# A change to a kernel

A Trainium2 kernel in raw Bass. Each change is traced through the code before it is run; then its result is given, and at the end why.

## The inputs

From the reference program:

~~~python
kernel_name = 'mk_metaformer_d1_conv_nchw256_r2_adef15'
~~~

The reference program's inputs, by name, type and shape:

~~~text
x: float32 [16, 128, 32, 32]
L0_conv_W_qkv: float32 [384, 128]
L0_conv_W_out: float32 [128, 128]
L0_conv_b_out: float32 [128]
L0_conv_g_norm: float32 [128]
L0_conv_g_out: float32 [128]
L0_ffn_gate_w: float32 [128, 8]
L0_ffn_gate_b: float32 [8]
L0_ffn_W1: float32 [8, 128, 256]
L0_ffn_b1: float32 [8, 256]
L0_ffn_W2: float32 [8, 256, 128]
L0_ffn_b2: float32 [8, 128]
~~~

## The kernel

This version passes the check below. Parts that the changes do not touch are left out, as marked.

~~~python
from contextlib import ExitStack
import concourse.bass as bass
from concourse import mybir
ALU = mybir.AluOpType
ACT = mybir.ActivationFunctionType
X_AXIS = mybir.AxisListType.X
F32 = mybir.dt.float32
F32R = mybir.dt.float32r
P = 128
BATCH, CH, TOK = 16, 128, 1024
TILES = TOK // P
HALF = TOK // 2
HT = HALF // P
HEADS, HEAD_DIM = 4, 32
EXPERTS, HIDDEN = 8, 256
# ... lines 16 to 40 stand in the diff
        self.index = pair * 2 + parity
    def plus(self, n):
        return Image(self.pair + (self.parity + n) // 2, (self.parity + n) % 2)
def wait(eng, sem, value):
    if not isinstance(value, int) or value > 0:
        eng.wait_ge(sem, value)
def build(nc, x, w_qkv, w_out, b_out, g_norm, g_out, gate_w, gate_b, w1, b1, w2, b2, out):
# ... lines 48 to 52 left out
    with ExitStack() as ctx:
        def sb(name, shape, dt=F32):
            return ctx.enter_context(nc.sbuf_tensor(name, shape, dt))
        def sem(name):
            return ctx.enter_context(nc.semaphore(name))
        hidden_ps = ctx.enter_context(nc.psum_tensor("hidden_ps", [P, HB, HALF], F32))
        y_ps = ctx.enter_context(nc.psum_tensor("y_ps", [P, 2, HALF], F32))
        ab = ctx.enter_context(nc.psum_tensor("ab", [P, 2, HALF], F32))
# ... lines 61 to 68 left out
        g_out_bc = sb("g_out_bc", [P, P])
        b_out_bc = sb("b_out_bc", [P, P])
        gate_b_bc = sb("gate_b_bc", [P, EXPERTS])
        gate_w_sb = sb("gate_w_sb", [P, EXPERTS])
        w_mean = sb("w_mean", [P, 3])
# ... lines 74 to 76 left out
        wqkv_h = sb("wqkv_h", [P, 3 * P], F32R)
        wqkv_l = sb("wqkv_l", [P, 3 * P], F32R)
        w_out_t = sb("w_out_t", [P, P])
        b1_t = sb("b1_t", [P, EXPERTS * KT])
# ... lines 81 to 86 left out
        xh = sb("xh", [P, TOK], F32R)
        xl = sb("xl", [P, TOK], F32R)
        x_tok = sb("x_tok", [P, 2, TILES, CH])
        bn1 = sb("bn1", [P, TILES, 6])
        st1 = sb("st1", [P, 5, TILES])
        r1 = sb("r1", [P, TILES])
        qkv = sb("qkv", [P, TILES, 3 * P])
        q_stat = sb("q_stat", [P, 3, TILES * HEADS])
        k_part = sb("k_part", [P, P])
        k_max = sb("k_max", [P, 1])
# ... lines 97 to 99 left out
        mix = sb("mix", [P, 2, P])
        q_ch = sb("q_ch", [P, 2, TOK])
        square = sb("square", [P, 2, HALF])
        ss = sb("ss", [P, 2, TILES])
        r_rms = sb("r_rms", [P, TILES])
        x1_tok = sb("x1_tok", [P, TILES, CH])
        bn2 = sb("bn2", [P, TILES, 6])
        st2 = sb("st2", [P, 6, TILES])
        r2 = sb("r2", [P, TILES])
        xf_tok = sb("xf_tok", [P, TILES, CH])
        x1_ch = sb("x1_ch", [P, 2, TOK])
        xf_ch = sb("xf_ch", [P, TOK])
        xfh = sb("xfh", [P, 2, TOK], F32R)
        xfl = sb("xfl", [P, 2, TOK], F32R)
        gate = sb("gate", [P, 6, TILES, EXPERTS])
        gate_stat = sb("gate_stat", [P, 7, TILES])
# ... lines 116 to 122 stand in the diff
        wqkv_c = cw[:, 0, 1, 0:3 * P].rearrange("p (j c) -> p j c", j=3)
        w1_raw = cw[:, 1, 0:4, :].rearrange("p a n -> p (a n)")
        w2_raw = cw[:, 1, 4:8, :].rearrange("p a n -> p (a n)")
        s_load_qkv, s_load_small, s_load_experts = sem("load_qkv"), sem("load_small"), sem("load_experts")
        s_const, s_ident = sem("const_done"), sem("ident_done")
        s_wqkv, s_wtr, s_wready = sem("wqkv_centered"), sem("weights_transposed"), sem("weights_ready")
# ... lines 129 to 131 left out
        s_x_tr = sem("x_transposed")
        s_x_tok = sem("x_tok_done")
        s_st1 = sem("stats1_step")
        s_r1 = sem("r1_done")
        s_qkv_mm, s_qkv = sem("qkv_product"), sem("qkv_scaled")
        s_q_max, s_k_part = sem("q_max"), sem("k_part_max")
        s_q_sub, s_k_sub = sem("q_shifted"), sem("k_shifted")
        s_kt_mm, s_k_max, s_kb_mm = sem("k_max_transposed"), sem("k_max_step"), sem("k_max_spread")
        s_exp = sem("exp_done")
        s_q_sum, s_q_norm = sem("q_sum_step"), sem("q_normalised")
        s_c_mm, s_ctx, s_m_mm, s_mix = sem("context"), sem("context_step"), sem("mix_product"), sem("mix_done")
        s_q_tr, s_q_ch = sem("q_transposed"), sem("q_ch_done")
        s_fin, s_square, s_ss = sem("attention_out"), sem("square_done"), sem("square_sum")
        s_rms, s_y, s_x1 = sem("rms_step"), sem("normed_out"), sem("x1_done")
        s_st2, s_r2, s_xf = sem("stats2_step"), sem("r2_done"), sem("xf_done")
        s_o_tr, s_x1_ch = sem("x1_transposed"), sem("x1_ch_done")
        s_g_tr, s_xf_ch = sem("xf_transposed"), sem("xf_ch_done")
        s_xf_split = sem("xf_split")
# ... lines 150 to 156 stand in the diff
        WREADY = 7
        POOL_CONSTS = 4 + EXPERTS
        CREDIT, STORE_CREDIT = 4, 16
        READ_OUT = {"F0": (s_y, 2, 1), "F1": (s_y, 2, 2), "X0": (s_x_tok, 2, 1), "X1": (s_x_tok, 2, 2),
                    "O0": (s_x1_ch, 2, 1), "O1": (s_x1_ch, 2, 2), "G0": (s_xf_ch, 2, 1), "G1": (s_xf_ch, 2, 2),
                    "L": (s_gate, GATE, 1), "KT": (s_k_max, 2, 1), "KB": (s_k_sub, 1, 1), "W": (s_cw_rows, 1, 1),
# ... lines 163 to 178 stand in the diff
            with eng.Fori(0, BATCH // 2 - 1) as pair:
                for parity in range(2):
# ... lines 181 to 316 left out
        def _(act):
            act.dma_start(w_out_raw[:, :], w_out).then_inc(s_load_small, 16)
            act.dma_start(b1_raw[:, :], b1.rearrange("e (k p) -> (e k) p", p=P)).then_inc(s_load_small, 16)
            act.dma_start(b2_raw[:, :], b2).then_inc(s_load_small, 16)
            act.dma_start(g_out_bc[:, :], g_out.partition_broadcast(P)).then_inc(s_load_small, 16)
# ... lines 322 to 397 stand in the diff
            for i in range(HEADS):
                rows = slice(i * HEAD_DIM, (i + 1) * HEAD_DIM)
                for j in range(HEADS):
                    dve.memset(head_mask[rows, j * HEAD_DIM:(j + 1) * HEAD_DIM],
                               float(HEAD_DIM) ** -0.5 if i == j else 0.0)
            dve.memset(cw_tok[:, 1, :, :], 0.0)
            dve.memset(w_mean[:, 0:1], 0.0).then_inc(s_weighted, CREDIT)
            dve.wait_ge(s_weighted, CREDIT)
            dve.wait_ge(s_const, POOL_CONSTS)
            dve.wait_ge(s_ident, 2)
            dve.wait_ge(s_load_qkv, 32)
            dve.tensor_tensor(wqkv_c, wqkv_raw, g_norm_bc[:, :].unsqueeze(1).broadcast_to((P, 3, P)),
                              ALU.mult).then_inc(s_wqkv, 1)
            dve.wait_ge(s_wqkv, 1)
            dve.tensor_reduce(w_mean[:, :], wqkv_c, X_AXIS, ALU.add).then_inc(s_wqkv, 1)
# ... lines 413 to 429 left out
            def split_experts():
# ... lines 431 to 435 left out
                dve.tensor_tensor(w1l[:, :, :].rearrange("p e n -> p (e n)"), w1_raw, w1f.bitcast(F32),
                                  ALU.subtract).then_inc(s_wsplit, 1)
# ... lines 438 to 445 stand in the diff
                h, e = u // EXPERTS, u % EXPERTS
                if e % 4 == 0:
                    dve.wait_ge(s_cw_in[h][e // 4], b.index * 16 + 16)
                dve.wait_ge(s_added, b.index * UNITS + u + 1 - WB + CREDIT)
                dve.wait_ge(s_down, b.index * UNITS + u + 1)
# ... lines 451 to 513 stand in the diff
                    dve.wait_ge(s_st2, base + k)
                mean_e, m2_e, mean_o, m2_o = (bn2[:, :, k] for k in (1, 2, 4, 5))
                then(dve.tensor_tensor(st2[:, 0, :], mean_e, mean_o, ALU.subtract), 2)
                then(dve.tensor_tensor(st2[:, 4, :], mean_e, mean_o, ALU.add), 3)
                then(dve.tensor_tensor(st2[:, 1, :], m2_e, m2_o, ALU.add), 4)
                dve.tensor_scalar(st2[:, 5, :], st2[:, 4, :], 0.5, None, ALU.mult)
                dve.tensor_scalar(st2[:, 1, :], st2[:, 1, :], 1.0 / CH, LN_T_EPS, ALU.mult, ALU.add).then_inc(s_st2, 1)
                then(dve.scalar_tensor_tensor(out=st2[:, 2, :], in0=st2[:, 0, :], scalar=0.25, in1=st2[:, 0, :],
                                              op0=ALU.mult, op1=ALU.mult), 6)
                dve.tensor_tensor(st2[:, 3, :], st2[:, 1, :], st2[:, 2, :], ALU.add).then_inc(s_st2, 1)
            def stats1(base):
# ... lines 525 to 530 left out
                dve.tensor_scalar(st1[:, 3, :], st1[:, 1, :], 1.0 / CH, RMS_EPS * LN_C_EPS / CH, ALU.mult, ALU.add)
                then(dve.scalar_tensor_tensor(out=st1[:, 2, :], in0=st1[:, 0, :], scalar=0.25, in1=st1[:, 0, :],
# ... lines 533 to 575 stand in the diff
                    dve.wait_ge(s_x_tok, n * 2 + h + 1)
                    if h == 0:
# ... lines 578 to 603 stand in the diff
                if s == DVE_SLOT["k_max"]:
                    dve.wait_ge(s_kt_mm, n + 1)
                    dve.tensor_reduce(k_max[:, :], ab[:, BANK_OF["KT"], 0:P], X_AXIS, ALU.max).then_inc(s_k_max, 1)
                    dve.wait_ge(s_k_max, n * 2 + 1)
                    dve.tensor_scalar(k_diag[:, :], ident[:, :], k_max[:, 0:1], None, ALU.mult).then_inc(s_k_max, 1)
# ... lines 609 to 611 left out
                    dve.tensor_tensor(k, k, ab[:, BANK_OF["KB"], 0:P].unsqueeze(1).broadcast_to((P, TILES, P)),
                                      ALU.subtract).then_inc(s_k_sub, 1)
# ... lines 614 to 620 left out
                if s == DVE_SLOT["ctx"]:
                    dve.wait_ge(s_c_mm, n + 1)
                    wait(dve, s_m_mm, n)
                    wait(dve, s_mix, n)
                    dve.tensor_tensor(ctx_t[:, :], ab[:, BANK_OF["C"], 0:P], head_mask[:, :], ALU.mult).then_inc(s_ctx, 1)
# ... lines 626 to 631 stand in the diff
                                             op1=ALU.add).then_inc(s_mix, 1)
            run(dve, body)
        @block.tensor
        def _(pe):
            def parts(out_ap, lhs, rhs, start, stop):
                (lh, ll), (rh, rl) = lhs, rhs
                pe.matmul(out_ap, lh, rh, start=start, stop=False)
                pe.matmul(out_ap, ll, rh, start=False, stop=False)
                return pe.matmul(out_ap, lh, rl, start=False, stop=stop)
            def up(b, s):
# ... lines 642 to 647 stand in the diff
                      (xfh[:, b.parity, cols], xfl[:, b.parity, cols]), True, True).then_inc(s_up, 1)
            def down(b, s):
                u, e, k = s // KT, s // KT % EXPERTS, s % KT
                if k == 0:
# ... lines 652 to 658 stand in the diff
            pe.wait_ge(s_ident, 2)
            pe.wait_ge(s_const, POOL_CONSTS)
            for j in range(3):
                last = pe.transpose(ab[:, 0, j * P:(j + 1) * P], wqkv_raw[:, j, :], ident[:, :])
            last.then_inc(s_wtr, 1)
# ... lines 664 to 666 left out
            pe.transpose(ab[:, 1, P:P + n], b1_raw[:, :], ident[0:n, 0:n])
            pe.transpose(ab[:, 1, P + n:P + n + EXPERTS], b2_raw[:, :],
# ... lines 669 to 691 stand in the diff
                                                 mix[:, a2.parity, :], start=True, stop=True)
                            last.then_inc(s_fin, 1)
                        for h in [h for h in range(2) if s == PE_SLOT[f"O{h}"]]:
                            if h == 0:
                                pe.wait_ge(s_x1, n + 1)
                            turn(f"O{h}", lambda k: x1_tok[:, h * HT + k, :], s_o_tr)
                        for h in [h for h in range(2) if s == PE_SLOT[f"G{h}"]]:
                            if h == 0:
                                pe.wait_ge(s_xf, n + 1)
# ... lines 701 to 714 stand in the diff
                        for h in [h for h in range(2) if s == PE_SLOT[f"X{h}"]]:
                            if h == 0:
                                pe.wait_ge(s_x_in[a1.parity], a1.pair * 16 + 16)
                            turn(f"X{h}", lambda k: x_sb[:, a1.parity, (h * HT + k) * P:(h * HT + k + 1) * P],
                                 s_x_tr)
# ... lines 720 to 729 stand in the diff
                        if s == PE_SLOT["KB"]:
                            pe.wait_ge(s_k_max, n * 2 + 2)
                            pe.matmul(claim("KB")[:, 0:P], ones[:, :], k_diag[:, :], start=True,
                                      stop=True).then_inc(s_kb_mm, 1)
                        if s == PE_SLOT["C"]:
                            pe.wait_ge(s_exp, n * 2 + 2)
                            bank = claim("C")
# ... lines 737 to 743 left out
                        if s == PE_SLOT["M"]:
                            pe.wait_ge(s_ctx, n * 2 + 1)
                            pe.matmul(claim("M")[:, 0:P], ctx_t[:, :], w_out_t[:, :], start=True,
                                      stop=True).then_inc(s_m_mm, 1)
                        for h in [h for h in range(2) if s == PE_SLOT[f"T{h}"]]:
# ... lines 749 to 760 stand in the diff
                        up(a2, s)
            run(pe, body)
# ... lines 763 to 783 left out
~~~

## The check

Each version is built for the chip and then run in the instruction-level simulator with its race detector on. The run must end, and the outputs must be finite and agree with the reference within bounds. A version can fail by a data race, a semaphore race, a deadlock, NaN or inf, wrong values, a read of memory that it has not written, or a refusal by the build. The simulator fills memory that was never written with NaN and refuses most reads of bytes that still belong to an earlier tile.

## Change 1, to the kernel above

~~~diff
--- before.py
+++ after.py
@@ -16,25 +16,28 @@
 KT = HIDDEN // P
 SLOTS = 2 * EXPERTS * KT
 UNITS = 2 * EXPERTS
-AHEAD = 3
+AHEAD = 4
+LOW_AHEAD = 3
 WB = 4
 HB = 4
+GB = 8
+PICKS = 2
 LN_C_EPS, LN_T_EPS, RMS_EPS = 1e-6, 1e-5, 1e-12
 PE_SLOT = {"F0": 0, "F1": 1, "X0": 7, "X1": 8, "O0": 9, "O1": 10, "G0": 12, "G1": 13, "Q0": 14, "Q1": 14,
            "Q2": 15, "Q3": 15, "Q4": 16, "Q5": 16, "Q6": 17, "Q7": 17, "L": 18, "KT": 20, "KB": 22, "W": 25,
-           "C": 26, "T0": 27, "M": 28, "T1": 28}
+           "C": 26, "M": 27, "T0": 28, "T1": 28}
 ACT_SLOT = {"square0": 1, "square1": 2, "x_tok0": 8, "x_tok1": 9, "x1_ch0": 10, "x1_ch1": 11, "xf_ch0": 13,
             "xf_ch1": 14, "exp": 23, "cw_rows": 26, "q_ch0": 28, "q_ch1": 29}
-DVE_SLOT = {"ss0": 2, "ss1": 3, "norm0": 5, "norm1": 6, "bn2_0": 8, "bn2_1": 9, "bn1_0": 10, "xf": 11, "bn1_1": 12,
+BANK_OF = {"F0": 0, "F1": 1, "X0": 0, "X1": 1, "O0": 0, "O1": 1, "G0": 0, "G1": 1, "Q0": 0, "Q1": 1, "Q2": 0, "Q3": 1, "Q4": 0, "Q5": 1, "Q6": 0, "Q7": 1, "L": 0, "KT": 1, "KB": 0, "W": 1, "C": 0, "M": 1, "T0": 0, "T1": 1}
+DVE_SLOT = {"ss0": 2, "ss1": 3, "norm0": 5, "norm1": 6, "bn2_0": 8, "bn2_1": 9, "stats2": 9, "bn1_0": 10, "xf0": 11, "xf1": 11, "bn1_1": 12, "stats1": 12,
             "qkv0": 14, "qkv1": 14, "qkv2": 15, "qkv3": 15, "qkv4": 16, "qkv5": 16, "qkv6": 17, "qkv7": 17,
-            "scores": 18, "q_max": 19, "k_part": 20, "k_max": 21, "k_shift": 22, "pick0": 24, "q_sum": 25,
-            "pick1": 24, "pick2": 24, "ctx": 27, "mix": 29}
+            "scores": 18, "q_max": 19, "k_part": 20, "k_max": 21, "k_shift": 22, "pick": 24, "q_sum": 25,
+            "ctx": 27, "mix": 29}
 POOL_SLOT = {"rms": 3, "x_high": 5, "x_low": 6, "x1": 7, "r2": 10, "r1": 12, "xf_high": 14, "xf_low": 15,
              "q_shift": 20, "q_norm": 25}
+STAGE_1 = ("X0", "X1", "Q0", "Q1", "Q2", "Q3", "Q4", "Q5", "Q6", "Q7", "KT", "KB", "C", "M", "T0", "T1")
 STAGE_2 = ("F0", "F1", "O0", "O1", "G0", "G1", "L", "W")
-BANK_USES = [(name, n % 2, 2 if name in STAGE_2 else 1) for n, name in enumerate(
-    sorted(PE_SLOT, key=lambda name: (PE_SLOT[name], name not in STAGE_2, list(PE_SLOT).index(name))))]
-BANK_OF = {name: bank for name, bank, _ in BANK_USES}
+BANK_ORDER = sorted(STAGE_2 + STAGE_1, key=lambda name: PE_SLOT[name])
 class Image:
     def __init__(self, pair, parity):
         self.pair, self.parity = pair, parity
@@ -116,7 +119,8 @@
         cw_tok = sb("cw_tok", [P, 2, EXPERTS, TILES])
         cw_rows = sb("cw_rows", [EXPERTS * TILES, P])
         cw = sb("cw", [P, 2, EXPERTS, HALF])
-        gh = sb("gh", [P, HB, HALF], F32R)
+        gelu = sb("gelu", [P, HB, HALF])
+        gh = sb("gh", [P, GB, HALF], F32R)
         gl = sb("gl", [P, HB, HALF], F32R)
         weighted = sb("weighted", [P, WB, HALF])
         wqkv_raw = cw[:, 0, 0, 0:3 * P].rearrange("p (j c) -> p j c", j=3)
@@ -150,7 +154,7 @@
         s_lg_mm, s_gate, s_gate_exp = sem("logits"), sem("gate_step"), sem("gate_exp")
         s_cw_mm, s_cw_rows, s_scratch = sem("cw_transposed"), sem("cw_rows_done"), sem("cw_in_dram")
         s_cw_in = [[sem(f"cw_in{h}{q}") for q in range(2)] for h in range(2)]
-        s_up, s_gelu, s_hi, s_lo = sem("up_done"), sem("gelu_done"), sem("high_done"), sem("low_done")
+        s_up, s_gelu, s_lo = sem("up_done"), sem("gelu_done"), sem("low_done")
         s_down, s_weighted, s_added = sem("down_done"), sem("weighted_done"), sem("added_done")
         s_out = [[sem(f"stored{p}{h}") for h in range(2)] for p in range(2)]
         ST1, ST2, GATE = 5, 7, 19
@@ -163,16 +167,21 @@
                     "C": (s_ctx, 2, 2), "T0": (s_q_ch, 2, 1), "M": (s_mix, 1, 1), "T1": (s_q_ch, 2, 2)}
         READ_OUT.update({f"Q{t}": (s_qkv, TILES, t + 1) for t in range(TILES)})
         def last_read_of(name, a1, a2):
-            order = [n for n, bank, _ in BANK_USES if bank == BANK_OF[name]]
-            stage = {n: st for n, _, st in BANK_USES}
-            image = {1: a1, 2: a2}
+            def stage(n):
+                return 2 if n in STAGE_2 else 1
+            order = [n for n in BANK_ORDER if BANK_OF[n] == BANK_OF[name]]
+            image = {1: None if a1 is None else a1.index, 2: None if a2 is None else a2.index}
+            before = {1: (BATCH if a1 is None else a1.index) - 1, 2: -1 if a2 is None else a2.index - 1}
             for n in reversed(order[:order.index(name)]):
-                if image[stage[n]] is not None:
+                if image[stage(n)] is not None:
                     s, per, k = READ_OUT[n]
-                    return s, image[stage[n]].index * per + k
-            s, per, k = READ_OUT[order[-1]]
-            before = (a1.index if a1 is not None else BATCH) - 1
-            return s, before * per + k
+                    return s, image[stage(n)] * per + k
+            for n in reversed(order):
+                index = before[stage(n)]
+                if not isinstance(index, int) or index >= 0:
+                    s, per, k = READ_OUT[n]
+                    return s, index * per + k
+            return None, 0
         def run(eng, body):
             body(None, Image(0, 0), None)
             body(None, Image(0, 1), Image(0, 0))
@@ -322,76 +331,76 @@
             act.dma_start(b_out_bc[:, :], b_out.partition_broadcast(P)).then_inc(s_load_small, 16)
             act.dma_start(gate_b_bc[:, :], gate_b.partition_broadcast(P)).then_inc(s_load_small, 16)
             act.dma_start(gate_w_sb[:, :], gate_w).then_inc(s_load_small, 16)
-            def gelu(b, s):
+            def gelu_high(b, s):
                 act.wait_ge(s_up, b.index * SLOTS + s + 1)
-                bank = hidden_ps[:, s % HB, :]
-                act.activation(bank, bank, ACT.Gelu, bias=b1_t[:, s % UNITS:s % UNITS + 1]).then_inc(s_gelu, 1)
-            def high(b, s):
-                act.wait_ge(s_gelu, b.index * SLOTS + s + 1)
-                act.activation(gh[:, s % HB, :], hidden_ps[:, s % HB, :], ACT.Copy).then_inc(s_hi, 1)
+                act.activation(gh[:, s % GB, :], hidden_ps[:, s % HB, :], ACT.Gelu, bias=b1_t[:, s % UNITS:s % UNITS + 1])
+            def gelu_full(b, s):
+                wait(act, s_lo, b.index * SLOTS + s + 1 - HB)
+                act.activation(gelu[:, s % HB, :], hidden_ps[:, s % HB, :], ACT.Gelu,
+                               bias=b1_t[:, s % UNITS:s % UNITS + 1]).then_inc(s_gelu, 1)
             def body(b, a1, a2):
-                for s in range(SLOTS):
-                    if a2 is not None:
-                        n = a2.index
-                        for h in [h for h in range(2) if s == ACT_SLOT[f"square{h}"]]:
-                            act.wait_ge(s_fin, n * 2 + h + 1)
-                            act.activation(square[:, h, :], ab[:, BANK_OF[f"F{h}"], :], ACT.Square).then_inc(s_square, 1)
-                        for h in [h for h in range(2) if s == ACT_SLOT[f"x1_ch{h}"]]:
-                            if h == 0:
-                                for k in range(2):
-                                    act.wait_ge(s_out[a2.parity][k], a2.pair * 16 + STORE_CREDIT)
-                            act.wait_ge(s_o_tr, n * 2 + h + 1)
-                            act.activation(x1_ch[:, a2.parity, h * HALF:(h + 1) * HALF],
-                                           ab[:, BANK_OF[f"O{h}"], :], ACT.Copy).then_inc(s_x1_ch, 1)
-                        for h in [h for h in range(2) if s == ACT_SLOT[f"xf_ch{h}"]]:
-                            act.wait_ge(s_g_tr, n * 2 + h + 1)
-                            if h == 0:
-                                wait(act, s_xf_split, n * 2)
-                                wait(act, s_lg_mm, n)
-                            act.activation(xf_ch[:, h * HALF:(h + 1) * HALF], ab[:, BANK_OF[f"G{h}"], :], ACT.Copy).then_inc(s_xf_ch, 1)
-                        if s == ACT_SLOT["exp"]:
-                            act.wait_ge(s_gate, n * GATE + 3)
-                            act.activation(gate[:, 1, :, :], gate[:, 0, :, :], ACT.Exp).then_inc(s_gate_exp, 1)
-                        if s == ACT_SLOT["cw_rows"]:
-                            wait(act, s_scratch, n * 16)
-                            act.wait_ge(s_cw_mm, n + 1)
-                            act.activation(cw_rows[:, :], ab[0:EXPERTS * TILES, BANK_OF["W"], 0:P],
-                                           ACT.Copy).then_inc(s_cw_rows, 1)
-                    if a1 is not None:
-                        n = a1.index
-                        for h in [h for h in range(2) if s == ACT_SLOT[f"x_tok{h}"]]:
-                            if h == 0:
-                                wait(act, s_x1, n - 1)
-                            act.wait_ge(s_x_tr, n * 2 + h + 1)
-                            act.activation(x_tok[:, a1.parity, h * HT:(h + 1) * HT, :].rearrange("p t c -> p (t c)"),
-                                           ab[:, BANK_OF[f"X{h}"], :], ACT.Copy).then_inc(s_x_tok, 1)
-                        if s == ACT_SLOT["exp"]:
-                            for sem_sub, j in ((s_q_sub, 0), (s_k_sub, 1)):
-                                act.wait_ge(sem_sub, n + 1)
-                                part = qkv[:, :, j * P:(j + 1) * P]
-                                act.activation(part, part, ACT.Exp).then_inc(s_exp, 1)
-                        for h in [h for h in range(2) if s == ACT_SLOT[f"q_ch{h}"]]:
-                            act.wait_ge(s_q_tr, n * 2 + h + 1)
-                            if h == 0:
-                                wait(act, s_fin, (n - 1) * 2)
-                            act.activation(q_ch[:, a1.parity, h * HALF:(h + 1) * HALF], ab[:, BANK_OF[f"T{h}"], :],
-                                           ACT.Copy).then_inc(s_q_ch, 1)
-                    if b is not None:
-                        if s + AHEAD < SLOTS:
-                            gelu(b, s + AHEAD)
-                        elif a2 is not None:
-                            gelu(a2, s + AHEAD - SLOTS)
-                        if s + AHEAD - 1 < SLOTS:
-                            high(b, s + AHEAD - 1)
-                        elif a2 is not None:
-                            high(a2, s + AHEAD - 1 - SLOTS)
+                for slot in range(SLOTS):
+                    def of_slot(part):
+                        if b is not None:
+                            if slot + AHEAD < SLOTS:
+                                part(b, slot + AHEAD)
+                            elif a2 is not None:
+                                part(a2, slot + AHEAD - SLOTS)
+                    steps(slot, a1, a2)
+                    of_slot(gelu_high)
+                    steps(slot + 0.5, a1, a2)
+                    of_slot(gelu_full)
                 if b is None and a2 is not None:
                     act.wait_ge(s_wready, WREADY)
-                    gelu(a2, 0)
-                    gelu(a2, 1)
-                    high(a2, 0)
-                    gelu(a2, 2)
-                    high(a2, 1)
+                    for s in range(AHEAD):
+                        gelu_high(a2, s)
+                        gelu_full(a2, s)
+            def steps(s, a1, a2):
+                if a2 is not None:
+                    n = a2.index
+                    for h in [h for h in range(2) if s == ACT_SLOT[f"square{h}"]]:
+                        act.wait_ge(s_fin, n * 2 + h + 1)
+                        act.activation(square[:, h, :], ab[:, BANK_OF[f"F{h}"], :], ACT.Square).then_inc(s_square, 1)
+                    for h in [h for h in range(2) if s == ACT_SLOT[f"x1_ch{h}"]]:
+                        if h == 0:
+                            for k in range(2):
+                                act.wait_ge(s_out[a2.parity][k], a2.pair * 16 + STORE_CREDIT)
+                        act.wait_ge(s_o_tr, n * 2 + h + 1)
+                        act.activation(x1_ch[:, a2.parity, h * HALF:(h + 1) * HALF],
+                                       ab[:, BANK_OF[f"O{h}"], :], ACT.Copy).then_inc(s_x1_ch, 1)
+                    for h in [h for h in range(2) if s == ACT_SLOT[f"xf_ch{h}"]]:
+                        act.wait_ge(s_g_tr, n * 2 + h + 1)
+                        if h == 0:
+                            wait(act, s_xf_split, n * 2)
+                            wait(act, s_lg_mm, n)
+                        act.activation(xf_ch[:, h * HALF:(h + 1) * HALF], ab[:, BANK_OF[f"G{h}"], :], ACT.Copy).then_inc(s_xf_ch, 1)
+                    if s == ACT_SLOT["exp"]:
+                        act.wait_ge(s_gate, n * GATE + 3)
+                        act.activation(gate[:, 1, :, :], gate[:, 0, :, :], ACT.Exp).then_inc(s_gate_exp, 1)
+                    if s == ACT_SLOT["cw_rows"]:
+                        wait(act, s_scratch, n * 16)
+                        act.wait_ge(s_cw_mm, n + 1)
+                        act.activation(cw_rows[:, :], ab[0:EXPERTS * TILES, BANK_OF["W"], 0:P],
+                                       ACT.Copy).then_inc(s_cw_rows, 1)
+                if a1 is not None:
+                    n = a1.index
+                    for h in [h for h in range(2) if s == ACT_SLOT[f"x_tok{h}"]]:
+                        if h == 0:
+                            wait(act, s_x1, n - 1)
+                        act.wait_ge(s_x_tr, n * 2 + h + 1)
+                        act.activation(x_tok[:, a1.parity, h * HT:(h + 1) * HT, :].rearrange("p t c -> p (t c)"),
+                                       ab[:, BANK_OF[f"X{h}"], :], ACT.Copy).then_inc(s_x_tok, 1)
+                    if s == ACT_SLOT["exp"]:
+                        for sem_sub, j in ((s_q_sub, 0), (s_k_sub, 1)):
+                            act.wait_ge(sem_sub, n + 1)
+                            part = qkv[:, :, j * P:(j + 1) * P]
+                            act.activation(part, part, ACT.Exp).then_inc(s_exp, 1)
+                    for h in [h for h in range(2) if s == ACT_SLOT[f"q_ch{h}"]]:
+                        act.wait_ge(s_q_tr, n * 2 + h + 1)
+                        if h == 0:
+                            wait(act, s_fin, (n - 1) * 2)
+                        act.activation(q_ch[:, a1.parity, h * HALF:(h + 1) * HALF], ab[:, BANK_OF[f"T{h}"], :],
+                                       ACT.Copy).then_inc(s_q_ch, 1)
             run(act, body)
         @block.vector
         def _(dve):
@@ -438,8 +447,8 @@
                 dve.tensor_tensor(w2l[:, :, :].rearrange("p e n -> p (e n)"), w2_raw, w2f.bitcast(F32),
                                   ALU.subtract).then_inc(s_wsplit, 1)
             def low(b, s):
-                dve.wait_ge(s_hi, b.index * SLOTS + s + 1)
-                dve.tensor_tensor(gl[:, s % HB, :], hidden_ps[:, s % HB, :], gh[:, s % HB, :].bitcast(F32),
+                dve.wait_ge(s_gelu, b.index * SLOTS + s + 1)
+                dve.tensor_tensor(gl[:, s % HB, :], gelu[:, s % HB, :], gh[:, s % GB, :].bitcast(F32),
                                   ALU.subtract).then_inc(s_lo, 1)
             def weigh(b, s):
                 u = s // KT
@@ -451,63 +460,68 @@
                 dve.scalar_tensor_tensor(out=weighted[:, u % WB, :], in0=y_ps[:, u % 2, :], scalar=b2_t[:, e:e + 1],
                                          in1=cw[:, h, e, :], op0=ALU.add, op1=ALU.mult).then_inc(s_weighted, 1)
             def body(b, a1, a2):
-                for s in range(SLOTS):
-                    if a2 is not None:
-                        n = a2.index
-                        for h in [h for h in range(2) if s == DVE_SLOT[f"ss{h}"]]:
-                            if h == 0:
-                                wait(dve, s_rms, n * 2)
-                            dve.wait_ge(s_square, n * 2 + h + 1)
-                            dve.tensor_reduce(ss[:, 0, h * HT:(h + 1) * HT],
-                                              square[:, h, :].rearrange("p (t c) -> p t c", c=CH),
-                                              X_AXIS, ALU.add).then_inc(s_ss, 1)
-                        for h in [h for h in range(2) if s == DVE_SLOT[f"norm{h}"]]:
-                            dve.wait_ge(s_rms, n * 2 + 2)
-                            if h == 0:
-                                wait(dve, s_o_tr, n * 2)
-                                wait(dve, s_xf, n)
-                            for t in range(h * HT, (h + 1) * HT):
-                                k = t - h * HT
-                                last = dve.scalar_tensor_tensor(
-                                    out=x1_tok[:, t, :], in0=ab[:, BANK_OF[f"F{h}"], k * P:(k + 1) * P], scalar=r_rms[:, t:t + 1],
-                                    in1=g_out_bc[:, :], op0=ALU.mult, op1=ALU.mult)
-                            last.then_inc(s_y, 1)
-                        for h in [h for h in range(2) if s == DVE_SLOT[f"bn2_{h}"]]:
-                            dve.wait_ge(s_x1, n + 1)
-                            if h == 0:
-                                wait(dve, s_r2, n)
-                            for t in range(h * HT, (h + 1) * HT):
-                                last = dve.bn_stats(bn2[:, t, :], x1_tok[:, t, :])
-                        if s == DVE_SLOT["bn2_1"]:
-                            base = n * ST2
-                            last.then_inc(s_st2, 1)
-                            dve.wait_ge(s_st2, base + 1)
-                            stats2(base)
-                        if s == DVE_SLOT["xf"]:
-                            dve.wait_ge(s_r2, n + 1)
-                            wait(dve, s_g_tr, n * 2)
-                            for t in range(TILES):
-                                last = dve.tensor_scalar(xf_tok[:, t, :], x1_tok[:, t, :], st2[:, 5, t:t + 1],
-                                                         r2[:, t:t + 1], ALU.subtract, ALU.mult)
-                            last.then_inc(s_xf, 1)
-                        if s == DVE_SLOT["scores"]:
-                            gate_scores(n)
-                        for k in [k for k in range(3) if s == DVE_SLOT[f"pick{k}"]]:
-                            gate_pick(n, k)
-                    if a1 is not None:
-                        attention(s, a1, a2)
+                for slot in range(SLOTS):
+                    steps(slot, a1, a2)
                     if b is not None:
-                        if s + AHEAD - 1 < SLOTS:
-                            low(b, s + AHEAD - 1)
+                        if slot + LOW_AHEAD < SLOTS:
+                            low(b, slot + LOW_AHEAD)
                         elif a2 is not None:
-                            low(a2, s + AHEAD - 1 - SLOTS)
-                        if s % KT == KT - 1:
-                            weigh(b, s)
+                            low(a2, slot + LOW_AHEAD - SLOTS)
+                    steps(slot + 0.5, a1, a2)
+                    if b is not None and slot % KT == KT - 1:
+                        weigh(b, slot)
                 if b is None and a2 is None:
                     split_experts()
                 if b is None and a2 is not None:
-                    low(a2, 0)
-                    low(a2, 1)
+                    for s in range(LOW_AHEAD):
+                        low(a2, s)
+            def steps(s, a1, a2):
+                if a2 is not None:
+                    n = a2.index
+                    for h in [h for h in range(2) if s == DVE_SLOT[f"ss{h}"]]:
+                        if h == 0:
+                            wait(dve, s_rms, n * 2)
+                        dve.wait_ge(s_square, n * 2 + h + 1)
+                        dve.tensor_reduce(ss[:, 0, h * HT:(h + 1) * HT],
+                                          square[:, h, :].rearrange("p (t c) -> p t c", c=CH),
+                                          X_AXIS, ALU.add).then_inc(s_ss, 1)
+                    for h in [h for h in range(2) if s == DVE_SLOT[f"norm{h}"]]:
+                        dve.wait_ge(s_rms, n * 2 + 2)
+                        if h == 0:
+                            wait(dve, s_o_tr, n * 2)
+                            wait(dve, s_xf, n)
+                        for t in range(h * HT, (h + 1) * HT):
+                            k = t - h * HT
+                            last = dve.scalar_tensor_tensor(
+                                out=x1_tok[:, t, :], in0=ab[:, BANK_OF[f"F{h}"], k * P:(k + 1) * P], scalar=r_rms[:, t:t + 1],
+                                in1=g_out_bc[:, :], op0=ALU.mult, op1=ALU.mult)
+                        last.then_inc(s_y, 1)
+                    for h in [h for h in range(2) if s == DVE_SLOT[f"bn2_{h}"]]:
+                        dve.wait_ge(s_x1, n + 1)
+                        if h == 0:
+                            wait(dve, s_r2, n)
+                        for t in range(h * HT, (h + 1) * HT):
+                            last = dve.bn_stats(bn2[:, t, :], x1_tok[:, t, :])
+                        if h == 1:
+                            last.then_inc(s_st2, 1)
+                    if s == DVE_SLOT["stats2"]:
+                        dve.wait_ge(s_st2, n * ST2 + 1)
+                        stats2(n * ST2)
+                    for h in [h for h in range(2) if s == DVE_SLOT[f"xf{h}"]]:
+                        if h == 0:
+                            dve.wait_ge(s_r2, n + 1)
+                            wait(dve, s_g_tr, n * 2)
+                        for t in range(h * HT, (h + 1) * HT):
+                            last = dve.tensor_scalar(xf_tok[:, t, :], x1_tok[:, t, :], st2[:, 5, t:t + 1],
+                                                     r2[:, t:t + 1], ALU.subtract, ALU.mult)
+                        last.then_inc(s_xf, 1)
+                    if s == DVE_SLOT["scores"]:
+                        gate_scores(n)
+                    first = 4 + int((s - DVE_SLOT["pick"]) * 2) * PICKS
+                    for k in range(max(first, 4), min(first + PICKS, GATE + 1)):
+                        gate_pick(n, k)
+                if a1 is not None:
+                    attention(s, a1, a2)
             def stats2(base):
                 def then(ins, k):
                     ins.then_inc(s_st2, 1)
@@ -533,43 +547,60 @@
                                               op0=ALU.mult, op1=ALU.mult), 3)
                 then(dve.tensor_tensor(st1[:, 2, :], st1[:, 2, :], st1[:, 3, :], ALU.add), 4)
                 dve.tensor_scalar(st1[:, 4, :], st1[:, 2, :], 1.0 + RMS_EPS / CH, None, ALU.mult).then_inc(s_st1, 1)
-            def gate_step(n, k, ins):
-                ins.then_inc(s_gate, 1)
-                dve.wait_ge(s_gate, n * GATE + k)
             def over_experts(k):
                 return gate_stat[:, k, :].unsqueeze(2).broadcast_to((P, TILES, EXPERTS))
             def gate_scores(n):
                 logits = ab[:, BANK_OF["L"], 0:TILES * EXPERTS].rearrange("p (t e) -> p t e", e=EXPERTS)
                 dve.wait_ge(s_lg_mm, n + 1)
-                gate_step(n, 1, dve.tensor_tensor(gate[:, 2, :, :], logits, gate_b_bc[:, :].unsqueeze(1).broadcast_to(
-                    (P, TILES, EXPERTS)), ALU.add))
-                gate_step(n, 2, dve.tensor_reduce(gate_stat[:, 0, :], gate[:, 2, :, :], X_AXIS, ALU.max))
+                dve.tensor_tensor(gate[:, 2, :, :], logits, gate_b_bc[:, :].unsqueeze(1).broadcast_to(
+                    (P, TILES, EXPERTS)), ALU.add).then_inc(s_gate, 1)
+                dve.wait_ge(s_gate, n * GATE + 1)
+                dve.tensor_reduce(gate_stat[:, 0, :], gate[:, 2, :, :], X_AXIS, ALU.max).then_inc(s_gate, 1)
+                dve.wait_ge(s_gate, n * GATE + 2)
                 dve.tensor_tensor(gate[:, 0, :, :], gate[:, 2, :, :], over_experts(0), ALU.subtract).then_inc(s_gate, 1)
-            def gate_pick(n, part):
+            def gate_pick(n, k):
                 ranks = rank[:, :].unsqueeze(1).broadcast_to((P, TILES, EXPERTS))
-                g = lambda k: gate[:, k, :, :]
-                if part == 0:
+                exps, probs, first, rest, second = (gate[:, i, :, :] for i in range(1, 6))
+                def maximum(j, src):
+                    return dve.tensor_reduce(gate_stat[:, j, :], src, X_AXIS, ALU.max)
+                if k == 4:
                     dve.wait_ge(s_gate_exp, n + 1)
-                    gate_step(n, 4, dve.tensor_reduce(gate_stat[:, 1, :], g(1), X_AXIS, ALU.add))
-                    gate_step(n, 5, dve.reciprocal(gate_stat[:, 2, :], gate_stat[:, 1, :]))
-                    gate_step(n, 6, dve.tensor_tensor(g(2), g(1), over_experts(2), ALU.mult))
-                if part == 1:
-                    gate_step(n, 7, dve.tensor_reduce(gate_stat[:, 3, :], g(2), X_AXIS, ALU.max))
-                    gate_step(n, 8, dve.tensor_tensor(g(3), g(2), over_experts(3), ALU.is_equal))
-                    gate_step(n, 9, dve.tensor_tensor(g(3), g(3), ranks, ALU.mult))
-                    gate_step(n, 10, dve.tensor_reduce(gate_stat[:, 4, :], g(3), X_AXIS, ALU.max))
-                    gate_step(n, 11, dve.tensor_tensor(g(3), g(3), over_experts(4), ALU.is_equal))
-                if part == 2:
-                    gate_step(n, 12, dve.scalar_tensor_tensor(out=g(4), in0=g(3), scalar=-2.0, in1=g(2),
-                                                              op0=ALU.mult, op1=ALU.add))
-                    gate_step(n, 13, dve.tensor_reduce(gate_stat[:, 5, :], g(4), X_AXIS, ALU.max))
-                    gate_step(n, 14, dve.tensor_tensor(g(5), g(4), over_experts(5), ALU.is_equal))
-                    gate_step(n, 15, dve.tensor_tensor(g(5), g(5), ranks, ALU.mult))
-                    gate_step(n, 16, dve.tensor_reduce(gate_stat[:, 6, :], g(5), X_AXIS, ALU.max))
-                    gate_step(n, 17, dve.tensor_tensor(g(5), g(5), over_experts(6), ALU.is_equal))
-                    gate_step(n, 18, dve.tensor_tensor(g(3), g(3), g(5), ALU.add))
+                    step = dve.tensor_reduce(gate_stat[:, 1, :], exps, X_AXIS, ALU.add)
+                else:
+                    dve.wait_ge(s_gate, n * GATE + k - 1)
+                if k == 5:
+                    step = dve.reciprocal(gate_stat[:, 2, :], gate_stat[:, 1, :])
+                if k == 6:
+                    step = dve.tensor_tensor(probs, exps, over_experts(2), ALU.mult)
+                if k == 7:
+                    step = maximum(3, probs)
+                if k == 8:
+                    step = dve.tensor_tensor(first, probs, over_experts(3), ALU.is_equal)
+                if k == 9:
+                    step = dve.tensor_tensor(first, first, ranks, ALU.mult)
+                if k == 10:
+                    step = maximum(4, first)
+                if k == 11:
+                    step = dve.tensor_tensor(first, first, over_experts(4), ALU.is_equal)
+                if k == 12:
+                    step = dve.scalar_tensor_tensor(out=rest, in0=first, scalar=-2.0, in1=probs, op0=ALU.mult,
+                                                    op1=ALU.add)
+                if k == 13:
+                    step = maximum(5, rest)
+                if k == 14:
+                    step = dve.tensor_tensor(second, rest, over_experts(5), ALU.is_equal)
+                if k == 15:
+                    step = dve.tensor_tensor(second, second, ranks, ALU.mult)
+                if k == 16:
+                    step = maximum(6, second)
+                if k == 17:
+                    step = dve.tensor_tensor(second, second, over_experts(6), ALU.is_equal)
+                if k == 18:
+                    step = dve.tensor_tensor(first, first, second, ALU.add)
+                if k == 19:
                     wait(dve, s_cw_mm, n)
-                    dve.tensor_tensor(cw_tok[:, 0, :, :].rearrange("p e t -> p t e"), g(3), g(2), ALU.mult).then_inc(s_gate, 1)
+                    step = dve.tensor_tensor(cw_tok[:, 0, :, :].rearrange("p e t -> p t e"), first, probs, ALU.mult)
+                step.then_inc(s_gate, 1)
             def attention(s, a1, a2):
                 n = a1.index
                 for h in [h for h in range(2) if s == DVE_SLOT[f"bn1_{h}"]]:
@@ -578,26 +609,26 @@
                         wait(dve, s_r1, n)
                     for t in range(h * HT, (h + 1) * HT):
                         last = dve.bn_stats(bn1[:, t, :], x_tok[:, a1.parity, t, :])
-                if s == DVE_SLOT["bn1_1"]:
-                    last.then_inc(s_st1, 1)
+                    if h == 1:
+                        last.then_inc(s_st1, 1)
+                if s == DVE_SLOT["stats1"]:
                     dve.wait_ge(s_st1, n * ST1 + 1)
                     stats1(n * ST1)
-                if True:
-                    for t in [t for t in range(TILES) if s == DVE_SLOT[f"qkv{t}"]]:
-                        if t == 0:
-                            dve.wait_ge(s_r1, n + 1)
-                            wait(dve, s_c_mm, n)
-                            wait(dve, s_q_tr, n * 2)
-                        dve.wait_ge(s_qkv_mm, n * TILES + t + 1)
-                        bank = BANK_OF[f"Q{t}"]
-                        dve.tensor_scalar(qkv[:, t, :], ab[:, bank, 0:3 * P], r1[:, t:t + 1], None,
-                                          ALU.mult).then_inc(s_qkv, 1)
+                for t in [t for t in range(TILES) if s == DVE_SLOT[f"qkv{t}"]]:
+                    if t == 0:
+                        dve.wait_ge(s_r1, n + 1)
+                        wait(dve, s_c_mm, n)
+                        wait(dve, s_q_tr, n * 2)
+                    dve.wait_ge(s_qkv_mm, n * TILES + t + 1)
+                    dve.tensor_scalar(qkv[:, t, :], ab[:, BANK_OF[f"Q{t}"], 0:3 * P], r1[:, t:t + 1], None,
+                                      ALU.mult).then_inc(s_qkv, 1)
                 if s == DVE_SLOT["q_max"]:
                     dve.wait_ge(s_qkv, n * TILES + TILES)
                     dve.tensor_reduce(q_stat[:, 0, :].rearrange("p (t h) -> p t h", h=HEADS),
                                       qkv[:, :, 0:P].rearrange("p t (h d) -> p t h d", d=HEAD_DIM),
                                       X_AXIS, ALU.max).then_inc(s_q_max, 1)
                 if s == DVE_SLOT["k_part"]:
+                    dve.wait_ge(s_qkv, n * TILES + TILES)
                     wait(dve, s_kt_mm, n)
                     dve.tensor_reduce(k_part[:, :], qkv[:, :, P:2 * P].rearrange("p t c -> p c t"),
                                       X_AXIS, ALU.max).then_inc(s_k_part, 1)
@@ -626,6 +657,7 @@
                     dve.reciprocal(k_recip[:, :], ab[:, BANK_OF["C"], P:P + 1]).then_inc(s_ctx, 1)
                 if s == DVE_SLOT["mix"]:
                     dve.wait_ge(s_m_mm, n + 1)
+                    dve.wait_ge(s_ctx, n * 2 + 2)
                     wait(dve, s_fin, (n - 1) * 2)
                     dve.scalar_tensor_tensor(out=mix[:, a1.parity, :], in0=ab[:, BANK_OF["M"], 0:P],
                                              scalar=k_recip[:, 0:1], in1=b_out_bc[:, :], op0=ALU.mult,
@@ -642,6 +674,7 @@
                 e, k, h = s // KT % EXPERTS, s % KT, s // UNITS
                 if s == 0:
                     pe.wait_ge(s_xf_split, b.index * 2 + 2)
+                wait(pe, s_gelu, b.index * SLOTS + s + 1 - HB)
                 cols = slice(h * HALF, (h + 1) * HALF)
                 rows = slice(k * P, (k + 1) * P)
                 parts(hidden_ps[:, s % HB, :], (w1h[:, e, rows], w1l[:, e, rows]),
@@ -652,7 +685,7 @@
                     pe.wait_ge(s_weighted, b.index * UNITS + u - 1 + CREDIT)
                 pe.wait_ge(s_lo, b.index * SLOTS + s + 1)
                 last = parts(y_ps[:, u % 2, :], (w2h[:, e * KT + k, :], w2l[:, e * KT + k, :]),
-                             (gh[:, s % HB, :], gl[:, s % HB, :]), k == 0, k == KT - 1)
+                             (gh[:, s % GB, :], gl[:, s % HB, :]), k == 0, k == KT - 1)
                 if k == KT - 1:
                     last.then_inc(s_down, 1)
             pe.wait_ge(s_wqkv, 6)
@@ -669,23 +702,24 @@
                          ident[0:EXPERTS, 0:EXPERTS]).then_inc(s_wtr, 1)
             pe.wait_ge(s_wready, WREADY)
             def body(b, a1, a2):
-                def claim(name):
+                def claim(name, known=()):
                     s, count = last_read_of(name, a1, a2)
-                    wait(pe, s, count)
+                    if s is not None and s not in known:
+                        wait(pe, s, count)
                     return ab[:, BANK_OF[name], :]
                 def turn(name, src, done):
                     bank = claim(name)
                     for k in range(HT):
                         last = pe.transpose(bank[:, k * P:(k + 1) * P], src(k), ident[:, :])
                     last.then_inc(done, 1)
-                for s in range(SLOTS):
+                def steps(s):
                     if a2 is not None:
                         n = a2.index
                         for h in [h for h in range(2) if s == PE_SLOT[f"F{h}"]]:
                             if h == 0:
                                 pe.wait_ge(s_mix, n + 1)
                                 pe.wait_ge(s_q_ch, n * 2 + 2)
-                            bank = claim(f"F{h}")
+                            bank = claim(f"F{h}", known=(s_mix, s_q_ch) if h == 0 else ())
                             for k in range(HT):
                                 t = h * HT + k
                                 last = pe.matmul(bank[:, k * P:(k + 1) * P], q_ch[:, a2.parity, t * P:(t + 1) * P],
@@ -701,14 +735,14 @@
                             turn(f"G{h}", lambda k: xf_tok[:, h * HT + k, :], s_g_tr)
                         if s == PE_SLOT["L"]:
                             pe.wait_ge(s_xf_ch, n * 2 + 2)
-                            bank = claim("L")
+                            bank = claim("L", known=(s_xf_ch,))
                             for t in range(TILES):
                                 last = pe.matmul(bank[:, t * EXPERTS:(t + 1) * EXPERTS], xf_ch[:, t * P:(t + 1) * P],
                                                  gate_w_sb[:, :], start=True, stop=True)
                             last.then_inc(s_lg_mm, 1)
                         if s == PE_SLOT["W"]:
                             pe.wait_ge(s_gate, n * GATE + GATE)
-                            pe.transpose(claim("W")[:, 0:P],
+                            pe.transpose(claim("W", known=(s_gate,))[:, 0:P],
                                          cw_tok[:, :, :, :].rearrange("p a e t -> p (a e t)"), ident[:, :]).then_inc(s_cw_mm, 1)
                     if a1 is not None:
                         n = a1.index
@@ -720,10 +754,9 @@
                         for t in [t for t in range(TILES) if s == PE_SLOT[f"Q{t}"]]:
                             if t == 0:
                                 pe.wait_ge(s_x_split, n * 2 + 2)
-                            if True:
-                                cols = slice(t * P, (t + 1) * P)
-                                parts(claim(f"Q{t}")[:, 0:3 * P], (xh[:, cols], xl[:, cols]),
-                                      (wqkv_h[:, :], wqkv_l[:, :]), True, True).then_inc(s_qkv_mm, 1)
+                            cols = slice(t * P, (t + 1) * P)
+                            parts(claim(f"Q{t}")[:, 0:3 * P], (xh[:, cols], xl[:, cols]),
+                                  (wqkv_h[:, :], wqkv_l[:, :]), True, True).then_inc(s_qkv_mm, 1)
                         if s == PE_SLOT["KT"]:
                             pe.wait_ge(s_k_part, n + 1)
                             pe.transpose(claim("KT")[:, 0:P], k_part[:, :], ident[:, :]).then_inc(s_kt_mm, 1)
@@ -749,12 +782,16 @@
                             if h == 0:
                                 pe.wait_ge(s_q_norm, n + 1)
                             turn(f"T{h}", lambda k: qkv[:, h * HT + k, 0:P], s_q_tr)
+                for slot in range(SLOTS):
+                    steps(slot)
                     if b is not None:
-                        if s + AHEAD < SLOTS:
-                            up(b, s + AHEAD)
+                        if slot + AHEAD < SLOTS:
+                            up(b, slot + AHEAD)
                         elif a2 is not None:
-                            up(a2, s + AHEAD - SLOTS)
-                        down(b, s)
+                            up(a2, slot + AHEAD - SLOTS)
+                    steps(slot + 0.5)
+                    if b is not None:
+                        down(b, slot)
                 if b is None and a2 is not None:
                     pe.wait_ge(s_wsplit, 4)
                     for s in range(AHEAD):
~~~

### Trace

1. The hunks, in order.
- Constants: AHEAD goes 3 to 4; LOW_AHEAD=3, GB=8 and PICKS=2 are new. M moves to slot 27 and T0 to 28. BANK_OF becomes explicit. DVE slots "xf" and "pick0..2" become "xf0", "xf1" and "pick"; "stats1" and "stats2" are new.
- Buffers: `gelu` [P, 4, 512] F32 is added, and `gh` grows to 8 slots. The semaphore s_hi goes.
- `last_read_of`: rewritten over BANK_ORDER.
- ACT: `gelu_high` writes gh from hidden_ps and `gelu_full` writes gelu from hidden_ps. Step code is split out.
- DVE `low`: waits s_gelu and reads gelu and gh.
- DVE body: low at slot+3, xf in two halves, picks spread over half slots, stats steps named.
- Gate: one pick per k, 4 to 19.
- Attention: waits on s_qkv and s_ctx are added.
- PE: `up` waits s_gelu, `down` reads gh[s % GB], `claim` takes `known`, and the loop is split around `up`.

2. Banks of ab. Bank 0 in slot order is F0, X0, O0, G0, Q0, Q2, Q4, Q6, L, KB, C, T0. Bank 1 is F1, X1, O1, G1, Q1, Q3, Q5, Q7, KT, W, M, T1. With a1=0 and a2=None, X0 has no predecessor in use: `before` is -1 for both stages, so the result is `None, 0`. The setup uses precede it behind WREADY. F0 for n>0 follows T0 of image a1.index-1 = n, with count 2n+1; this is known through `pe.wait_ge(s_q_ch, n * 2 + 2)`. L with a1=None follows G0 with s_xf_ch 2n+1, also covered by its 2n+2 wait. W follows KT on s_k_max, which is not in known, so it is waited. The claims hold.

3. Can the new order at slots 27 to 29 deadlock? T1 at PE slot 28 waits s_mix n+1. DVE mix at slot 29 needs s_m_mm (PE slot 27) and s_ctx (DVE slot 27). Before it, DVE slot 28 runs low(31), which needs gelu(31) from ACT slot 27, which needs up(31) from PE slot 27. `weigh` at DVE slot 27 needs down(27) from PE slot 27. None of these needs PE slot 28, so there is no cycle.

4. hidden_ps. `up(b, 4)` at slot 0 writes bank 0 and waits s_gelu >= 1. That increment is on gelu_full(0), and gelu_high(0) precedes it on ACT, whose queue the Trainium skill calls strict FIFO. Both reads of bank 0 are behind the wait.

5. gh with 8 slots. gelu_high(8) writes gh[0], last read by down(0). It waits for up(8), issued at PE slot 4 after down(0) through down(3). The skill says matmuls complete in program order, so this is ordered. `low(0)` precedes down(0) through s_lo.

6. The gelu buffer. gelu_full(4) writes gelu[0] after `wait(act, s_lo, ... s + 1 - HB)` = 1, which is low(0) done. This is ordered.

7. gl still has 4 slots. low(4) writes gl[0] at DVE slot 1, and down(0) reads gl[0]. Is down(0) complete first? low(4) waits s_gelu >= 5, hence gelu_full(4), hence up(4). PE slot 0 issues up(4) and only then down(0). With the old AHEAD of 3, up(4) was at slot 1, behind down(0); that protection is gone. The other candidate is `weigh`: weigh(b, 1) sits at DVE slot 1 after low(4), too late. In slots 0 and 1 the first possible step wait, ss0, is at slot 2. Nothing orders the two accesses.
A middle trip: low(12) at slot 9 writes gl[0]. The last weigh before it is at slot 7, whose s_down covers down(7), while down(8) reads gl[0] and is not covered. For odd s, low(13) at slot 10 follows weigh(9), which covers down(9). So each even s after the first few has an unordered write against a read, which is a data race on gl.

8. The xf split. The DVE writes four tiles for h=0, then four for h=1, and `last.then_inc(s_xf, 1)` stands inside the h loop. The count is now two per image. The consumers are unchanged: PE has `if h == 0: pe.wait_ge(s_xf, n + 1)` before G0 and no s_xf wait before G1.

9. Trip n=0, in the warm-up with a2=Image(0,0). The DVE finishes tiles 0..3 and s_xf becomes 1. PE G0 proceeds properly, and then G1 reads xf_tok tiles 4..7. Its claim follows O1 with s_x1_ch 2, which precedes xf and says nothing of xf1. No other PE wait between G0 and G1 covers the second increment: with b=None there is no up or down. The first read of tiles 4..7 is unordered with its first write, and could meet unwritten bytes depending on timing.

10. Trip n=1. s_xf is already 2 after image 0, so `wait_ge(s_xf, 2)` passes at once. G0 at slot 12 may read tiles 0..3 while the DVE at slot 11 writes them. O0 and O1 only prove x1 is done. For n=15 the wait is for 16 while image 0 to 14 have supplied 30. The DVE guard `wait(dve, s_xf, n)` in norm0 is loose too.

11. The picks. At s=24 first=4 gives k=4,5; at 24.5 k=6,7; at 27.5 k=18,19. That is 16 picks, with s_gate per image 3+16=19=GATE. W at PE slot 25 waits s_gate for 19, which the DVE reaches only at step 27.5. Before that the DVE runs weigh(25), which needs down(25), and PE issues down(25) only after the W step at slot 25.

12. Step 11 needs following. PE_SLOT["W"] is 25, and PE blocks in `steps(25)` on `pe.wait_ge(s_gate, n * GATE + GATE)`. The DVE at slot 24 does k=4,5, low(27), k=6,7; at slot 25 it does k=8,9, low(28), k=10,11, then weigh(25). weigh waits for s_down of unit 12, that is down(25), which is behind W. PE waits for picks 12..19, and those are behind weigh(25). This is a cycle whenever b and a2 both exist. In the warm-up b is None, there is no weigh, and it passes.

13. When is that first met? The bodies run (None, 0, -), then (None, 1, 0), then the main loop with b. The deadlock starts at slot 25 of the first trip with b. The G1 race of step 9 is in the second warm-up body, slot 13, long before, and gl's race is at slot 1 of the first trip with b. n=1's G0 is at slot 12 of that same trip.

14. Weighing. Two orderings are missing on every schedule, and both stand before the deadlock in program time. The xf_tok one comes first: the PE transposes tiles 4..7 with only the first half's increment awaited. A detector that reports as it runs should name this before the stall at W. A simulator that reports only the stall would give a deadlock instead, and a read of unwritten xf_tok bytes is a smaller possibility. The forecast is a data race.

Verdict before the run: it fails with a data race (chance of passing: 2 in 100).

### Result

The version failed with a data race.

~~~text
RaceCondition: Single-core race (core 0)
READ(xf_tok) without proper synchronization with prior op WRITE(xf_tok) which is DVE instruction #101, but this READ is only synchronized with DVE instructions through #100.
Prior Instruction I-1682 : DVE TensorScalarPtr out=[dt.float32@xf_tok_set+512:[[1024, 128], [1, 128]]] in=[dt.float32@x1_tok_set+512:[[1024, 128], [1, 128]], dt.float32@st2_set+44:[[48, 128], [1, 1]], dt.float32@r2_set+4:[[8, 128], [1, 1]]] op0=AluOpType.subtract reverse0=False op1=AluOpType.mult reverse1=False apply_transpose=False is_tensor_scalar_addr=False is_scalar_tensor_tensor=False is_tensor_tensor_scan=False negate_second_output=False 
Current Instruction I-3170 :  PE Matmult wait:S[x1_ch_done]>=2 out=[dt.float32@ab_set+512:[[1024, 128], [1, 128]]] in=[dt.float32@ident_set:[[128, 128], [1, 128]], dt.float32@xf_tok_set+512:[[1024, 128], [1, 128]]] start_tensor_calc=True stop_tensor_calc=True is_transpose=True tile_size=(128, 128) tile_position=(0, 0) 
  F
~~~

## Trying a fix

Steps 8 and 9: DVE #101 writes xf_tok tile 4 (+512); G1, holding x1_ch_done>=2, is ordered only through #100. Increment s_xf once, at h=1, preserving every per-image count. Step 7 needs s_down before even lows; step 12 needs all picks before DVE slot 25's low.

~~~diff
--- before.py
+++ after.py
@@ -22,5 +22,5 @@
 HB = 4
 GB = 8
-PICKS = 2
+PICKS = 6
 LN_C_EPS, LN_T_EPS, RMS_EPS = 1e-6, 1e-5, 1e-12
 PE_SLOT = {"F0": 0, "F1": 1, "X0": 7, "X1": 8, "O0": 9, "O1": 10, "G0": 12, "G1": 13, "Q0": 14, "Q1": 14,
@@ -448,4 +448,6 @@
                                   ALU.subtract).then_inc(s_wsplit, 1)
             def low(b, s):
+                if s % KT == 0:
+                    wait(dve, s_down, b.index * UNITS + s // KT - 1)
                 dve.wait_ge(s_gelu, b.index * SLOTS + s + 1)
                 dve.tensor_tensor(gl[:, s % HB, :], gelu[:, s % HB, :], gh[:, s % GB, :].bitcast(F32),
@@ -515,5 +517,6 @@
                             last = dve.tensor_scalar(xf_tok[:, t, :], x1_tok[:, t, :], st2[:, 5, t:t + 1],
                                                      r2[:, t:t + 1], ALU.subtract, ALU.mult)
-                        last.then_inc(s_xf, 1)
+                        if h == 1:
+                            last.then_inc(s_xf, 1)
                     if s == DVE_SLOT["scores"]:
                         gate_scores(n)
~~~

One s_xf increment per image makes n + 1 cover all eight tiles. low(4) now waits for unit 0, hence down(0), and the warm-up counts of -1 and 0 are skipped. Six picks per half slot finish at steps(25), before low and weigh need PE work behind W. The earlier s_down wait is the new deadlock risk; PE needs nothing from the low it delays before that down. Left-out Pool lines remain the main uncertainty. Chance of passing: 85 in 100.

The patched version passed the check.

The run confirms the forecast: the patched version passes, though it was not run on a chip. The patch cures the fault, and no run tested a hunk alone. It gives up G0's overlap with the second xf half and most of the spread of the picks, and even lows wait for `down(s - 3)` too. "Step 12 needs" is imprecise: step 12 names `weigh(25)`; `low(28)` depends on W only through the patch's `s_down` wait.

## Why change 1 failed

A wait on the writer's own semaphore, as on `s_xf` here, protects a read only if its count includes the increment behind the write that it reads, and it must do so for every image. The code and the message give this rule. Before the change all eight tiles stood behind one increment, so G0's wait also covered the later G1.

A chip would be exposed too: the Trainium skill, in "Trainium Architecture — The Big Picture", says engines run in parallel and synchronise only through semaphores, so PE may transpose stale tiles.

The trace in hindsight. The forecast was right. Steps 8 and 9 decided it, naming the exact pair.

Step 12, "In the warm-up b is None, there is no weigh, and it passes", is false: in the second warm-up body DVE `ctx` at 27 waits for `s_c_mm`, PE issues C at 26 behind W at 25, and W needs pick 19 at 27.5.

Step 13's "slot 25 of the first trip with b" should therefore be slot 25 of the second warm-up body.

Step 14's "both stand before the deadlock" holds only for xf_tok.

Step 7's "each even s after the first few" is false: with a1, low(18) and low(20) follow the qkv2 and qkv6 waits, which cover down(14) and down(16).

The failing run settles step 9. The gl race, image 1's G0 and the deadlock were never shown by a run of their own. The patched version closes all three by the code: the single increment keeps n + 1 right, even lows wait on `s_down`, and pick 19 falls in DVE slot 25, before that slot's low and weigh. Step 2's remark on the setup uses rested on left-out lines.

To carry over. When a producer's step is split so that its increment moves inside the loop, recount the increments per image and check each consumer half for a wait that covers its own part, in the first image and in a later one.
